# A change to a kernel

A Trainium2 kernel in Tile for eight cores. Each change is traced through the code before it is run; then its result is given, and at the end why.

## The reference

~~~python
import numpy as np
import jax
import jax.numpy as jnp
def _softmax(x, axis=-1):
    return jax.nn.softmax(x, axis=axis)
def _gelu(x):
    return jax.nn.gelu(x, approximate=True)
def _silu(x):
    return jax.nn.silu(x)
def _sigmoid(x):
    return jax.nn.sigmoid(x)
def _layernorm(x, axis=-1, eps=1e-05):
    m = jnp.mean(x, axis=axis, keepdims=True)
    v = jnp.var(x, axis=axis, keepdims=True)
    return (x - m) / jnp.sqrt(v + eps)
def _scatter_add(tgt, idx, src, axis=0):
    return tgt.at[idx].add(src)
def _segment_sum(src, seg, n):
    return jax.ops.segment_sum(src, seg, n)
kernel_name = 'mk_sandwich_d1_jaxref_r8_631e5f'
def setup_float32(seed: int=0):
    np.random.seed(seed)
    _w = jnp.asarray
    def _L0_attn_setup():
        import jax, jax.numpy as jnp
        import numpy as np
        B, N, E, HD = (4, 256, 256, 128)
        E2 = 2 * E
        EPS = 1e-06
        key = jax.random.key(0)
        ks = jax.random.split(key, 7)
        s = 0.02
        return {'x': jax.random.normal(ks[0], (B, N, E), dtype=jnp.float32), 'Wq1': jax.random.normal(ks[1], (E, HD), dtype=jnp.float32) * s, 'Wq2': jax.random.normal(ks[2], (HD, E2), dtype=jnp.float32) * s, 'Wk1': jax.random.normal(ks[3], (E, HD), dtype=jnp.float32) * s, 'Wk2': jax.random.normal(ks[4], (HD, E2), dtype=jnp.float32) * s, 'Wv': jax.random.normal(ks[5], (E, E2), dtype=jnp.float32) * s, 'Wo': jax.random.normal(ks[6], (E2, E), dtype=jnp.float32) * s, 'norm_w': jnp.ones((E2,), dtype=jnp.float32)}
    _L0_attn_in = _L0_attn_setup()
    def _L0_ffn_setup():
        import jax, jax.numpy as jnp
        import numpy as np
        N_BLOCKS = 6
        DIM = 256
        HIDDEN = 4 * DIM
        LN_EPS = 1e-05
        W_SCALE = 0.02
        def _block(x, w1, b1, w2, b2):
            h = jax.nn.gelu(jnp.einsum('bsd,hd->bsh', x, w1) + b1, approximate=False)
            return jnp.einsum('bsh,dh->bsd', h, w2) + b2 + x
        def _layernorm(x, g, b):
            mu = jnp.mean(x, axis=-1, keepdims=True)
            var = jnp.mean(jnp.square(x - mu), axis=-1, keepdims=True)
            return (x - mu) * jax.lax.rsqrt(var + LN_EPS) * g + b
        key = jax.random.key(0)
        ks = jax.random.split(key, 4)
        x = jax.random.normal(ks[0], (4, 256, DIM), dtype=jnp.float32)
        W1 = jax.random.normal(ks[1], (N_BLOCKS, HIDDEN, DIM), dtype=jnp.float32) * W_SCALE
        B1 = jnp.zeros((N_BLOCKS, HIDDEN), dtype=jnp.float32)
        W2 = jax.random.normal(ks[2], (N_BLOCKS, DIM, HIDDEN), dtype=jnp.float32) * W_SCALE
        B2 = jnp.zeros((N_BLOCKS, DIM), dtype=jnp.float32)
        LN_G = jnp.ones((N_BLOCKS - 1, DIM), dtype=jnp.float32)
        LN_B = jnp.zeros((N_BLOCKS - 1, DIM), dtype=jnp.float32)
        return {'x': x, 'W1': W1, 'B1': B1, 'W2': W2, 'B2': B2, 'LN_G': LN_G, 'LN_B': LN_B}
    _L0_ffn_in = _L0_ffn_setup()
    _d = {'L0_attn_x': _L0_attn_in['x'], 'L0_attn_Wq1': _L0_attn_in['Wq1'], 'L0_attn_Wq2': _L0_attn_in['Wq2'], 'L0_attn_Wk1': _L0_attn_in['Wk1'], 'L0_attn_Wk2': _L0_attn_in['Wk2'], 'L0_attn_Wv': _L0_attn_in['Wv'], 'L0_attn_Wo': _L0_attn_in['Wo'], 'L0_attn_norm_w': _L0_attn_in['norm_w'], 'L0_ffn_W1': _L0_ffn_in['W1'], 'L0_ffn_B1': _L0_ffn_in['B1'], 'L0_ffn_W2': _L0_ffn_in['W2'], 'L0_ffn_B2': _L0_ffn_in['B2'], 'L0_ffn_LN_G': _L0_ffn_in['LN_G'], 'L0_ffn_LN_B': _L0_ffn_in['LN_B']}
    _x0 = _d['L0_attn_x']
    _d['L0_attn_x'] = jax.random.normal(jax.random.fold_in(jax.random.key(0), 1), (4, 512, 256), dtype=_x0.dtype)
    del _x0
    return _d
def reference_float32(L0_attn_x, L0_attn_Wq1, L0_attn_Wq2, L0_attn_Wk1, L0_attn_Wk2, L0_attn_Wv, L0_attn_Wo, L0_attn_norm_w, L0_ffn_W1, L0_ffn_B1, L0_ffn_W2, L0_ffn_B2, L0_ffn_LN_G, L0_ffn_LN_B):
    def _L0_attn_ref(x, Wq1, Wq2, Wk1, Wk2, Wv, Wo, norm_w):
        import jax, jax.numpy as jnp
        import numpy as np
        B, N, E, HD = (4, 256, 256, 128)
        E2 = 2 * E
        EPS = 1e-06
        q = jax.nn.silu(x @ Wq1 @ Wq2)
        log_f_raw = x @ Wk1 @ Wk2
        v = x @ Wv
        f = jax.nn.sigmoid(log_f_raw)
        log_f = jax.nn.log_sigmoid(f)
        a = jnp.exp(log_f)
        k = 1.0 - a
        def combine(c1, c2):
            a1, b1 = c1
            a2, b2 = c2
            return (a1 * a2, a2 * b1 + b2)
        _, h = jax.lax.associative_scan(combine, (a, k * v), axis=1)
        out = q * h
        out = out * jax.lax.rsqrt(jnp.mean(out * out, axis=-1, keepdims=True) + EPS)
        out = out * norm_w
        return out @ Wo
    def _L0_ffn_ref(x, W1, B1, W2, B2, LN_G, LN_B):
        import jax, jax.numpy as jnp
        import numpy as np
        N_BLOCKS = 6
        DIM = 256
        HIDDEN = 4 * DIM
        LN_EPS = 1e-05
        W_SCALE = 0.02
        def _block(x, w1, b1, w2, b2):
            h = jax.nn.gelu(jnp.einsum('bsd,hd->bsh', x, w1) + b1, approximate=False)
            return jnp.einsum('bsh,dh->bsd', h, w2) + b2 + x
        def _layernorm(x, g, b):
            mu = jnp.mean(x, axis=-1, keepdims=True)
            var = jnp.mean(jnp.square(x - mu), axis=-1, keepdims=True)
            return (x - mu) * jax.lax.rsqrt(var + LN_EPS) * g + b
        for i in range(N_BLOCKS):
            x = _block(x, W1[i], B1[i], W2[i], B2[i])
            if i < N_BLOCKS - 1:
                x = _layernorm(x, LN_G[i], LN_B[i])
        return x
    x = L0_attn_x
    x = x + _layernorm(_L0_attn_ref(_layernorm(x, axis=-1), L0_attn_Wq1, L0_attn_Wq2, L0_attn_Wk1, L0_attn_Wk2, L0_attn_Wv, L0_attn_Wo, L0_attn_norm_w), axis=-1)
    x = x + _layernorm(_L0_ffn_ref(_layernorm(x, axis=-1), L0_ffn_W1, L0_ffn_B1, L0_ffn_W2, L0_ffn_B2, L0_ffn_LN_G, L0_ffn_LN_B), axis=-1)
    return x
_drawn_inputs = setup_float32
def setup_float32(seed=0):
    import zlib
    import numpy as np
    out = dict(_drawn_inputs(seed))
    spreads = {'L0_attn_norm_w': (1.0, 0.2),
     'L0_ffn_B1': (0.0, 0.1),
     'L0_ffn_B2': (0.0, 0.1),
     'L0_ffn_LN_G': (1.0, 0.2),
     'L0_ffn_LN_B': (0.0, 0.1)}
    factors = {'L0_attn_Wk1': 6.352, 'L0_attn_Wk2': 6.374}
    for name, (base, spread) in spreads.items():
        noise = np.random.default_rng([zlib.crc32(name.encode()), seed]).standard_normal(out[name].shape)
        drawn = base * np.exp(spread * noise) if base else spread * noise
        out[name] = jnp.asarray(drawn.astype(out[name].dtype))
    for name, factor in factors.items():
        out[name] = (out[name] * factor).astype(out[name].dtype)
    return out
def setup_inputs():
    return {k: jnp.asarray(v).astype(jnp.bfloat16) for k, v in setup_float32(0).items()}
def reference(**inputs):
    out = reference_float32(**{k: v.astype(jnp.float32) for k, v in inputs.items()})
    return jax.tree.map(lambda v: v.astype(jnp.bfloat16), out)
~~~

## The kernel

This version passes the check below.

~~~python
import numpy as np
import concourse.bass as bass
from concourse import mybir
from concourse.masks import make_identity
AF = mybir.ActivationFunctionType
ALU = mybir.AluOpType
BF = mybir.dt.bfloat16
F32 = mybir.dt.float32
CORES = ("core_a", "core_b", "hbm")
HALO = 96
NT = HALO + 256
D = 256
NB = 6
def input_shard_spec():
    return {
        "L0_attn_x": (("core_a", "core_b"), None, None),
        "L0_ffn_W1": (None, CORES, None),
        "L0_ffn_W2": (None, None, CORES),
    }
def kernel(tc, ins, outs):
    nc = tc.nc
    groups = [list(range(8))]
    x = ins["L0_attn_x"]
    out = outs[0]
    mask_src = nc.inline_tensor(
        np.concatenate([np.zeros((128, 1)), np.ones((128, 1))]).astype(np.float32), name="halo_mask")
    with (
        tc.sbuf_pool(name="const", bufs=1) as cp,
        tc.sbuf_pool(name="work", bufs=2) as wp,
        tc.psum_pool(name="ps", bufs=2) as pp,
    ):
        def ph(dtype=F32, name="h"):
            return pp.tile([128, 2, 512], F32, tag="h", name=name)
        def py(name="y"):
            return pp.tile([128, 512], F32, tag="y", name=name)
        def pt(dtype=F32, name="t"):
            return pp.tile([128, 512 if dtype == F32 else 1024], dtype, tag="t", name=name)
        half = nc.sync.partition_id() % 2
        x_sb = cp.tile([128, 2, D], BF, name="x_sb")
        x_h = cp.tile([128, D], BF, name="x_h")
        mask = cp.tile([128, 1], F32, name="mask")
        nc.sync.dma_start(out=x_sb[:], in_=x[0, bass.ds(half * 256, 256), :].rearrange("(t p) d -> p t d", p=128))
        nc.sync.dma_start(out=x_h[0:HALO, :], in_=x[0, bass.ds(half * (256 - HALO), HALO), :])
        nc.sync.dma_start(out=mask[:], in_=mask_src[bass.ds(half * 128, 128), :])
        w1s = cp.tile([128, NB, D], BF, name="w1s")
        w2s = cp.tile([128, 2, NB, 128], BF, name="w2s")
        nc.scalar.dma_start(out=w1s[:], in_=ins["L0_ffn_W1"].rearrange("n h d -> h n d"))
        for c in range(2):
            nc.scalar.dma_start(out=w2s[:, c], in_=ins["L0_ffn_W2"][:, c * 128:(c + 1) * 128, :].rearrange("n d h -> d n h"))
        wk1 = cp.tile([128, 2, 128], BF, name="wk1")
        wq1 = cp.tile([128, 2, 128], BF, name="wq1")
        wk2 = cp.tile([128, 512], BF, name="wk2")
        wq2 = cp.tile([128, 512], BF, name="wq2")
        wv = cp.tile([128, 2, 512], BF, name="wv")
        wo = cp.tile([128, 4, D], BF, name="wo")
        nc.sync.dma_start(out=wk1[:], in_=ins["L0_attn_Wk1"].rearrange("(c p) m -> p c m", p=128))
        nc.sync.dma_start(out=wk2[:], in_=ins["L0_attn_Wk2"][:, :])
        nc.sync.dma_start(out=wv[:], in_=ins["L0_attn_Wv"].rearrange("(c p) m -> p c m", p=128))
        nc.sync.dma_start(out=wq1[:], in_=ins["L0_attn_Wq1"].rearrange("(c p) m -> p c m", p=128))
        nc.sync.dma_start(out=wq2[:], in_=ins["L0_attn_Wq2"][:, :])
        nc.sync.dma_start(out=wo[:], in_=ins["L0_attn_Wo"].rearrange("(c p) m -> p c m", p=128))
        prm = cp.tile([128, 128], BF, name="prm")
        b2 = cp.tile([1, NB * D], BF, name="b2")
        nc.vector.memset(prm[:], 0.0)
        nc.sync.dma_start(out=prm[0:48, :], in_=ins["L0_ffn_B1"].rearrange("n (r p) -> (n r) p", p=128))
        nc.sync.dma_start(out=prm[48:58, :], in_=ins["L0_ffn_LN_G"].rearrange("n (r p) -> (n r) p", p=128))
        nc.sync.dma_start(out=prm[58:68, :], in_=ins["L0_ffn_LN_B"].rearrange("n (r p) -> (n r) p", p=128))
        nc.sync.dma_start(out=prm[68:72, :], in_=ins["L0_attn_norm_w"].rearrange("(r p) -> r p", p=128))
        nc.sync.dma_start(out=b2[:], in_=ins["L0_ffn_B2"].rearrange("(o n) d -> o (n d)", o=1))
        ident = cp.tile([128, 128], BF, name="ident")
        make_identity(nc, ident[:])
        nhalf = cp.tile([128, 1], F32, name="nhalf")
        nc.gpsimd.memset(nhalf[:], -0.5)
        ones = cp.tile([1, 128], BF, name="ones")
        nc.gpsimd.memset(ones[:], 1.0)
        def rstd_of(var_ap, eps, rows=128):
            r = wp.tile([128, 1], F32, name="rstd", bufs=4)
            ve = wp.tile([128, 1], F32, name="ve", bufs=4)
            nc.vector.tensor_scalar(ve[0:rows], var_ap, eps, None, op0=ALU.add)
            nc.gpsimd.tensor_tensor(r[0:rows], ve[0:rows], nhalf[0:rows], op=ALU.pow)
            return r
        def stats_of(src, rows=128):
            st = wp.tile([128, 6], F32, name="st", bufs=4)
            mv = wp.tile([128, 2], F32, name="mv", bufs=4)
            nc.vector.bn_stats(st[0:rows], src)
            nc.vector.bn_aggr(mv[0:rows], st[0:rows])
            return mv
        xnT = cp.tile([128, 2, NT], BF, name="xnT")
        tiles = [(x_h, HALO, 0), (x_sb[:, 0], 128, HALO), (x_sb[:, 1], 128, HALO + 128)]
        for j, (src, rows, col) in enumerate(tiles):
            src = src[0:rows, :]
            mv = stats_of(src, rows)
            r = rstd_of(mv[0:rows, 1:2], 1e-5, rows)
            if j == 0:
                rm = wp.tile([128, 1], F32, name="rm")
                nc.vector.tensor_tensor(rm[0:rows], r[0:rows], mask[0:rows], op=ALU.mult)
                r = rm
            xn = wp.tile([128, D], BF, name="xn", bufs=3)
            nc.vector.tensor_scalar(xn[0:rows], src, mv[0:rows, 0:1], r[0:rows], op0=ALU.subtract, op1=ALU.mult)
            p = pt(BF, name="xT")
            for c in range(2):
                nc.tensor.transpose(p[:, c * 128:c * 128 + rows], xn[0:rows, c * 128:(c + 1) * 128], ident[0:rows, 0:rows])
            nc.scalar.copy(xnT[:, :, col:col + rows], p[:, 0:256].rearrange("p (c t) -> p c t", c=2)[:, :, 0:rows])
        mineT = cp.tile([128, NB, 512], BF, name="mineT")
        pieces = [(0, 1), (1, 1), (2, 2), (4, 2)]
        every = [cp.tile([128, 8, n * 512], BF, name=f"every{i}") for i, n in pieces]
        def w_of(i):
            for (s, n), e in zip(pieces, every):
                if s <= i < s + n:
                    return e[:, :, (i - s) * 512:(i - s + 1) * 512]
        for i in range(NB):
            p = pt(BF, name="wT")
            for c in range(2):
                nc.tensor.transpose(p[:, c * 128:(c + 1) * 128], w1s[:, i, c * 128:(c + 1) * 128], ident[:])
            for c in range(2):
                nc.tensor.transpose(p[:, 256 + c * 128:256 + (c + 1) * 128], w2s[:, c, i, :], ident[:])
            nc.scalar.copy(mineT[:, i, :], p[:, 0:512])
        with tc.collective(replica_groups=groups, shared_outs=[e[:] for e in every], sems=4) as cc:
            for k, (s, n) in enumerate(pieces):
                cc.remote_dma_broadcast_einops(
                    every[k][:], mineT[:, s:s + n, :].rearrange("p n f -> p (n f)"), remote_sem=cc.sems[k],
                    repeat="R p f -> S p R f")
            for k in range(4):
                cc.wait_inc(cc.sems[k], 16, acquire=[every[k][:]])
        pc = cp.tile([128, 72], F32, name="pc")
        p = pt(BF, name="pT")
        nc.tensor.transpose(p[:, 0:128], prm[:], ident[:])
        nc.vector.tensor_copy(pc[:], p[:, 0:72])
        wos = cp.tile([128, 4, D], BF, name="wos")
        negw = cp.tile([128, 4], F32, name="negw")
        nc.vector.tensor_scalar(negw[:], pc[:, 68:72], -1.0, None, op0=ALU.mult)
        k1T = cp.tile([128, NT], BF, name="k1T")
        q1T = cp.tile([128, 256], BF, name="q1T")
        p = py(name="k1p")
        for c in range(2):
            nc.tensor.matmul(p[:, 0:NT], wk1[:, c], xnT[:, c, :], start=c == 0, stop=c == 1)
        nc.vector.tensor_copy(k1T[:], p[:, 0:NT])
        p = py(name="q1p")
        for c in range(2):
            nc.tensor.matmul(p[:, 0:256], wq1[:, c], xnT[:, c, HALO:NT], start=c == 0, stop=c == 1)
        nc.vector.tensor_copy(q1T[:], p[:, 0:256])
        oT = cp.tile([128, 4, 256], BF, name="oT")
        for c in range(4):
            cs = slice(c * 128, (c + 1) * 128)
            kv_ps = ph(name="kvp")
            nc.tensor.matmul(kv_ps[:, 0, 0:NT], wk2[:, cs], k1T[:], start=True, stop=True)
            for e in range(2):
                nc.tensor.matmul(kv_ps[:, 1, 0:NT], wv[:, e, cs], xnT[:, e, :], start=e == 0, stop=e == 1)
            q_ps = py(name="qp")
            nc.tensor.matmul(q_ps[:, 0:256], wq2[:, cs], q1T[:], start=True, stop=True)
            f = wp.tile([128, NT], F32, name="f")
            a = wp.tile([128, NT], F32, name="a")
            kv = wp.tile([128, NT], F32, name="kv")
            h = wp.tile([128, NT], BF, name="hscan")
            sq = wp.tile([128, 256], F32, name="sq")
            q = wp.tile([128, 256], BF, name="q")
            nc.scalar.activation(f[:], kv_ps[:, 0, 0:NT], AF.Sigmoid)
            nc.scalar.activation(a[:], f[:], AF.Sigmoid)
            nc.scalar.activation(sq[:], q_ps[:, 0:256], AF.Sigmoid)
            nc.vector.scalar_tensor_tensor(kv[:], a[:], 1.0, kv_ps[:, 1, 0:NT], op0=ALU.subtract, op1=ALU.mult)
            nc.vector.tensor_tensor_scan(h[:], a[:], kv[:], 0.0, op0=ALU.mult, op1=ALU.add)
            nc.vector.tensor_tensor(q[:], sq[:], q_ps[:, 0:256], op=ALU.mult)
            nc.vector.tensor_tensor(oT[:, c, :], q[:], h[:, HALO:NT], op=ALU.mult)
        for c in range(4):
            nc.vector.tensor_scalar(wos[:, c], wo[:, c], negw[:, c:c + 1], None, op0=ALU.mult)
        x1 = [None, None]
        xT = [None, None]
        def to_T(xn, gi):
            p = pt(BF, name="xnp")
            for c in range(2):
                nc.tensor.transpose(p[:, c * 128:(c + 1) * 128], xn[:, c * 128:(c + 1) * 128], ident[:])
            t = wp.tile([128, 2, 128], BF, name="xT", bufs=4)
            if gi is None:
                nc.vector.tensor_copy(t[:].rearrange("p c t -> p (c t)"), p[:, 0:256])
            else:
                for c in range(2):
                    g = pc[:, 48 + gi * 2 + c:49 + gi * 2 + c]
                    b = pc[:, 58 + gi * 2 + c:59 + gi * 2 + c]
                    if c == 0:
                        nc.vector.tensor_scalar(t[:, c], p[:, 0:128], g, b, op0=ALU.mult, op1=ALU.add)
                    else:
                        nc.scalar.activation(t[:, c], p[:, 128:256], AF.Identity, scale=g, bias=b)
            return t
        def attn_out(j):
            js = slice(j * 128, (j + 1) * 128)
            p = py(name="att")
            for c in range(4):
                nc.tensor.matmul(p[:, 0:256], oT[:, c, js], wos[:, c], start=c == 0, stop=c == 3)
            g = pt(name="gram")
            for c in range(4):
                nc.tensor.matmul(g[:, 0:128], oT[:, c, js], oT[:, c, js], start=c == 0, stop=c == 3)
            junk = wp.tile([128, 128], F32, name="junk")
            ms = wp.tile([128, 1], F32, name="ms")
            nc.vector.tensor_tensor_reduce(junk[:], g[:, 0:128], ident[:], op0=ALU.mult, op1=ALU.add,
                                           scale=1.0, scalar=0.0, accum_out=ms[:])
            mv = stats_of(p[:, 0:256])
            v2 = wp.tile([128, 1], F32, name="v2")
            nc.vector.scalar_tensor_tensor(v2[:], ms[:], 1e-5 / 512, mv[:, 1:2], op0=ALU.mult, op1=ALU.add)
            r = rstd_of(v2[:], 1e-11)
            z = wp.tile([128, D], F32, name="z")
            nc.vector.tensor_scalar(z[:], p[:, 0:256], mv[:, 0:1], r[:], op0=ALU.subtract, op1=ALU.mult)
            xo = cp.tile([128, D], F32, name=f"x1_{j}")
            nc.vector.tensor_tensor(xo[:], z[:], x_sb[:, j], op=ALU.add)
            x1[j] = xo
            mv = stats_of(xo[:])
            r = rstd_of(mv[:, 1:2], 1e-5)
            xn = wp.tile([128, D], BF, name="xnf", bufs=3)
            nc.vector.tensor_scalar(xn[:], xo[:], mv[:, 0:1], r[:], op0=ALU.subtract, op1=ALU.mult)
            xT[j] = to_T(xn, None)
        def ffn(i, j):
            w = w_of(i)
            hp = ph(name="hp")
            hv = hp[:].rearrange("p b (c t) -> p (b c) t", c=4)
            t = xT[j]
            hT = wp.tile([128, 8, 128], BF, name="hT")
            for r in range(8):
                for c in range(2):
                    nc.tensor.matmul(hv[:, r], w[:, r, c * 128:(c + 1) * 128], t[:, c], start=c == 0, stop=c == 1)
            for r in range(8):
                nc.scalar.activation(hT[:, r], hv[:, r], AF.Gelu, bias=pc[:, i * 8 + r:i * 8 + r + 1])
            y = py(name="yf")
            nc.tensor.matmul(y[:, 0:256], ones[:], b2[:, i * D:(i + 1) * D], start=True, stop=False)
            for c in range(2):
                nc.tensor.matmul(y[:, c * 128:(c + 1) * 128], t[:, c], ident[:], start=False, stop=False)
            for r in range(8):
                nc.tensor.matmul(y[:, 0:256], hT[:, r], w[:, r, 256:512], start=False, stop=r == 7)
            return y
        def ln(i, j, y):
            mv = stats_of(y[:, 0:256])
            r = rstd_of(mv[:, 1:2], 1e-5)
            xn = wp.tile([128, D], BF, name="xnf", bufs=3)
            nc.vector.tensor_scalar(xn[:], y[:, 0:256], mv[:, 0:1], r[:], op0=ALU.subtract, op1=ALU.mult)
            xT[j] = to_T(xn, i)
        o_mine = cp.tile([128, 2, D], BF, name="o_mine")
        o_all = [cp.tile([128, 8, D], BF, name=f"o_all{j}") for j in range(2)]
        def final(j, y):
            mv = stats_of(y[:, 0:256])
            r = rstd_of(mv[:, 1:2], 1e-5)
            z = wp.tile([128, D], F32, name="z")
            nc.vector.tensor_scalar(z[:], y[:, 0:256], mv[:, 0:1], r[:], op0=ALU.subtract, op1=ALU.mult)
            nc.vector.tensor_tensor(o_mine[:, j], z[:], x1[j][:], op=ALU.add)
        for j in range(2):
            attn_out(j)
        for i in range(NB):
            for j in range(2):
                y = ffn(i, j)
                if i < NB - 1:
                    ln(i, j, y)
                else:
                    final(j, y)
        with tc.collective(replica_groups=groups, shared_outs=[o[:] for o in o_all], sems=2) as cc:
            for j in range(2):
                cc.remote_dma_broadcast_einops(o_all[j][:], o_mine[:, j], remote_sem=cc.sems[j], repeat="R p f -> S p R f")
            for j in range(2):
                cc.wait_inc(cc.sems[j], 16, acquire=[o_all[j][:]])
        ov = out.rearrange("b (h t p) d -> t p (b h) d", t=2, p=128)
        for j in range(2):
            nc.sync.dma_start(out=ov[j], in_=o_all[j][:])
~~~

## The check

Each version is built for the chip and then run in the instruction-level simulator with its race detector on. The run must end, and the outputs must be finite and agree with the reference within bounds. A version can fail by a data race, a semaphore race, a deadlock, NaN or inf, wrong values, a read of memory that it has not written, or a refusal by the build. The simulator fills memory that was never written with NaN and refuses most reads of bytes that still belong to an earlier tile. Tile gives a tile its slot at its first write; tiles of one tag take their slots in the order in which the code first writes them, while other ready work may be reordered; a deadlock over slots is found when the kernel is built.

## Change 1, to the kernel above

~~~diff
--- before.py
+++ after.py
@@ -16,7 +16,9 @@
         "L0_attn_x": (("core_a", "core_b"), None, None),
         "L0_ffn_W1": (None, CORES, None),
         "L0_ffn_W2": (None, None, CORES),
+        "L0_ffn_B1": (None, CORES),
     }
+PW = 514
 def kernel(tc, ins, outs):
     nc = tc.nc
     groups = [list(range(8))]
@@ -29,7 +31,7 @@
         tc.sbuf_pool(name="work", bufs=2) as wp,
         tc.psum_pool(name="ps", bufs=2) as pp,
     ):
-        def ph(dtype=F32, name="h"):
+        def ph(name="h"):
             return pp.tile([128, 2, 512], F32, tag="h", name=name)
         def py(name="y"):
             return pp.tile([128, 512], F32, tag="y", name=name)
@@ -39,96 +41,90 @@
         x_sb = cp.tile([128, 2, D], BF, name="x_sb")
         x_h = cp.tile([128, D], BF, name="x_h")
         mask = cp.tile([128, 1], F32, name="mask")
-        nc.sync.dma_start(out=x_sb[:], in_=x[0, bass.ds(half * 256, 256), :].rearrange("(t p) d -> p t d", p=128))
-        nc.sync.dma_start(out=x_h[0:HALO, :], in_=x[0, bass.ds(half * (256 - HALO), HALO), :])
-        nc.sync.dma_start(out=mask[:], in_=mask_src[bass.ds(half * 128, 128), :])
         w1s = cp.tile([128, NB, D], BF, name="w1s")
         w2s = cp.tile([128, 2, NB, 128], BF, name="w2s")
-        nc.scalar.dma_start(out=w1s[:], in_=ins["L0_ffn_W1"].rearrange("n h d -> h n d"))
-        for c in range(2):
-            nc.scalar.dma_start(out=w2s[:, c], in_=ins["L0_ffn_W2"][:, c * 128:(c + 1) * 128, :].rearrange("n d h -> d n h"))
         wk1 = cp.tile([128, 2, 128], BF, name="wk1")
         wq1 = cp.tile([128, 2, 128], BF, name="wq1")
         wk2 = cp.tile([128, 512], BF, name="wk2")
         wq2 = cp.tile([128, 512], BF, name="wq2")
         wv = cp.tile([128, 2, 512], BF, name="wv")
         wo = cp.tile([128, 4, D], BF, name="wo")
-        nc.sync.dma_start(out=wk1[:], in_=ins["L0_attn_Wk1"].rearrange("(c p) m -> p c m", p=128))
-        nc.sync.dma_start(out=wk2[:], in_=ins["L0_attn_Wk2"][:, :])
+        prm = cp.tile([32, 128], BF, name="prm")
+        bbc = cp.tile([128, 5 * D], BF, name="bbc")
+        brow = cp.tile([128, NB * D], BF, name="brow")
+        nc.vector.memset(prm[:], 0.0)
+        nc.vector.memset(brow[:].bitcast(F32), 0.0)
+        nc.sync.dma_start(out=x_sb[:], in_=x[0, bass.ds(half * 256, 256), :].rearrange("(t p) d -> p t d", p=128))
+        nc.sync.dma_start(out=x_h[0:HALO, :], in_=x[0, bass.ds(half * (256 - HALO), HALO), :])
+        nc.sync.dma_start(out=mask[:], in_=mask_src[bass.ds(half * 128, 128), :])
+        nc.scalar.dma_start(out=wk1[:], in_=ins["L0_attn_Wk1"].rearrange("(c p) m -> p c m", p=128))
+        nc.scalar.dma_start(out=wk2[:], in_=ins["L0_attn_Wk2"][:, :])
+        nc.scalar.dma_start(out=prm[6:16, :], in_=ins["L0_ffn_LN_G"].rearrange("n (r p) -> (n r) p", p=128))
+        nc.scalar.dma_start(out=prm[16:20, :], in_=ins["L0_attn_norm_w"].rearrange("(r p) -> r p", p=128))
+        nc.scalar.dma_start(out=prm[0:6, :], in_=ins["L0_ffn_B1"][:, :])
         nc.sync.dma_start(out=wv[:], in_=ins["L0_attn_Wv"].rearrange("(c p) m -> p c m", p=128))
         nc.sync.dma_start(out=wq1[:], in_=ins["L0_attn_Wq1"].rearrange("(c p) m -> p c m", p=128))
         nc.sync.dma_start(out=wq2[:], in_=ins["L0_attn_Wq2"][:, :])
+        nc.sync.dma_start(out=w1s[:], in_=ins["L0_ffn_W1"].rearrange("n h d -> h n d"))
+        for c in range(2):
+            nc.sync.dma_start(out=w2s[:, c], in_=ins["L0_ffn_W2"][:, c * 128:(c + 1) * 128, :].rearrange("n d h -> d n h"))
+        nc.sync.dma_start(out=bbc[:], in_=ins["L0_ffn_LN_B"].rearrange("(o n) d -> o (n d)", o=1).partition_broadcast(128))
+        nc.sync.dma_start(out=brow[0:1, :], in_=ins["L0_ffn_B2"].rearrange("(o n) d -> o (n d)", o=1))
+        nc.sync.dma_start(out=brow[1:2, D:], in_=ins["L0_ffn_LN_B"].rearrange("(o n) d -> o (n d)", o=1))
         nc.sync.dma_start(out=wo[:], in_=ins["L0_attn_Wo"].rearrange("(c p) m -> p c m", p=128))
-        prm = cp.tile([128, 128], BF, name="prm")
-        b2 = cp.tile([1, NB * D], BF, name="b2")
-        nc.vector.memset(prm[:], 0.0)
-        nc.sync.dma_start(out=prm[0:48, :], in_=ins["L0_ffn_B1"].rearrange("n (r p) -> (n r) p", p=128))
-        nc.sync.dma_start(out=prm[48:58, :], in_=ins["L0_ffn_LN_G"].rearrange("n (r p) -> (n r) p", p=128))
-        nc.sync.dma_start(out=prm[58:68, :], in_=ins["L0_ffn_LN_B"].rearrange("n (r p) -> (n r) p", p=128))
-        nc.sync.dma_start(out=prm[68:72, :], in_=ins["L0_attn_norm_w"].rearrange("(r p) -> r p", p=128))
-        nc.sync.dma_start(out=b2[:], in_=ins["L0_ffn_B2"].rearrange("(o n) d -> o (n d)", o=1))
         ident = cp.tile([128, 128], BF, name="ident")
         make_identity(nc, ident[:])
         nhalf = cp.tile([128, 1], F32, name="nhalf")
         nc.gpsimd.memset(nhalf[:], -0.5)
-        ones = cp.tile([1, 128], BF, name="ones")
-        nc.gpsimd.memset(ones[:], 1.0)
-        def rstd_of(var_ap, eps, rows=128):
+        quarter = cp.tile([128, 1], F32, name="quarter")
+        nc.gpsimd.memset(quarter[:], 0.25)
+        hlf = cp.tile([128, 1], F32, name="hlf")
+        nc.gpsimd.memset(hlf[:], 0.5)
+        ones2 = cp.tile([128, 128], BF, name="ones2")
+        nc.gpsimd.memset(ones2[:], 0.0)
+        nc.gpsimd.memset(ones2[0:2, :], 1.0)
+        warm = cp.tile([128, 1], F32, name="warm")
+        nc.scalar.activation(warm[:], hlf[:], AF.Silu)
+        stats = []
+        for k in range(4):
+            st = cp.tile([128, 9], F32, name=f"st{k}")
+            nc.gpsimd.memset(st[:, 6:8], 0.0)
+            nc.gpsimd.memset(st[:, 8:9], 256 * 1e-5)
+            stats.append(st)
+        scount = [0]
+        def rpow(v, rows=128):
             r = wp.tile([128, 1], F32, name="rstd", bufs=4)
-            ve = wp.tile([128, 1], F32, name="ve", bufs=4)
-            nc.vector.tensor_scalar(ve[0:rows], var_ap, eps, None, op0=ALU.add)
-            nc.gpsimd.tensor_tensor(r[0:rows], ve[0:rows], nhalf[0:rows], op=ALU.pow)
+            nc.gpsimd.tensor_tensor(r[0:rows], v, nhalf[0:rows], op=ALU.pow)
             return r
-        def stats_of(src, rows=128):
-            st = wp.tile([128, 6], F32, name="st", bufs=4)
+        def stats_of(src, rows=128, eps=True):
+            st = stats[scount[0] % 4]
+            scount[0] += 1
             mv = wp.tile([128, 2], F32, name="mv", bufs=4)
-            nc.vector.bn_stats(st[0:rows], src)
-            nc.vector.bn_aggr(mv[0:rows], st[0:rows])
+            nc.vector.bn_stats(st[0:rows, 0:6], src)
+            nc.vector.bn_aggr(mv[0:rows], st[0:rows, 0:9 if eps else 6])
             return mv
-        xnT = cp.tile([128, 2, NT], BF, name="xnT")
-        tiles = [(x_h, HALO, 0), (x_sb[:, 0], 128, HALO), (x_sb[:, 1], 128, HALO + 128)]
-        for j, (src, rows, col) in enumerate(tiles):
-            src = src[0:rows, :]
+        def normed(src, rows=128, msk=None):
             mv = stats_of(src, rows)
-            r = rstd_of(mv[0:rows, 1:2], 1e-5, rows)
-            if j == 0:
-                rm = wp.tile([128, 1], F32, name="rm")
-                nc.vector.tensor_tensor(rm[0:rows], r[0:rows], mask[0:rows], op=ALU.mult)
-                r = rm
+            r = rpow(mv[0:rows, 1:2], rows)
+            xc = wp.tile([128, D], BF, name="xc", bufs=3)
+            nc.vector.tensor_scalar(xc[0:rows], src, mv[0:rows, 0:1], None, op0=ALU.subtract)
             xn = wp.tile([128, D], BF, name="xn", bufs=3)
-            nc.vector.tensor_scalar(xn[0:rows], src, mv[0:rows, 0:1], r[0:rows], op0=ALU.subtract, op1=ALU.mult)
-            p = pt(BF, name="xT")
+            if msk is None:
+                nc.vector.tensor_scalar(xn[0:rows], xc[0:rows], r[0:rows], None, op0=ALU.mult)
+            else:
+                nc.vector.tensor_scalar(xn[0:rows], xc[0:rows], r[0:rows], msk, op0=ALU.mult, op1=ALU.mult)
+            return xn
+        def transposed(xn, rows=128):
+            p = pt(BF, name="xTp")
             for c in range(2):
                 nc.tensor.transpose(p[:, c * 128:c * 128 + rows], xn[0:rows, c * 128:(c + 1) * 128], ident[0:rows, 0:rows])
+            return p
+        xnT = cp.tile([128, 2, NT], BF, name="xnT")
+        tiles = [(x_sb[:, 0], 128, HALO, None), (x_sb[:, 1], 128, HALO + 128, None), (x_h, HALO, 0, mask)]
+        for j, (src, rows, col, msk) in enumerate(tiles):
+            xn = normed(src[0:rows, :], rows, None if msk is None else msk[0:rows])
+            p = transposed(xn, rows)
             nc.scalar.copy(xnT[:, :, col:col + rows], p[:, 0:256].rearrange("p (c t) -> p c t", c=2)[:, :, 0:rows])
-        mineT = cp.tile([128, NB, 512], BF, name="mineT")
-        pieces = [(0, 1), (1, 1), (2, 2), (4, 2)]
-        every = [cp.tile([128, 8, n * 512], BF, name=f"every{i}") for i, n in pieces]
-        def w_of(i):
-            for (s, n), e in zip(pieces, every):
-                if s <= i < s + n:
-                    return e[:, :, (i - s) * 512:(i - s + 1) * 512]
-        for i in range(NB):
-            p = pt(BF, name="wT")
-            for c in range(2):
-                nc.tensor.transpose(p[:, c * 128:(c + 1) * 128], w1s[:, i, c * 128:(c + 1) * 128], ident[:])
-            for c in range(2):
-                nc.tensor.transpose(p[:, 256 + c * 128:256 + (c + 1) * 128], w2s[:, c, i, :], ident[:])
-            nc.scalar.copy(mineT[:, i, :], p[:, 0:512])
-        with tc.collective(replica_groups=groups, shared_outs=[e[:] for e in every], sems=4) as cc:
-            for k, (s, n) in enumerate(pieces):
-                cc.remote_dma_broadcast_einops(
-                    every[k][:], mineT[:, s:s + n, :].rearrange("p n f -> p (n f)"), remote_sem=cc.sems[k],
-                    repeat="R p f -> S p R f")
-            for k in range(4):
-                cc.wait_inc(cc.sems[k], 16, acquire=[every[k][:]])
-        pc = cp.tile([128, 72], F32, name="pc")
-        p = pt(BF, name="pT")
-        nc.tensor.transpose(p[:, 0:128], prm[:], ident[:])
-        nc.vector.tensor_copy(pc[:], p[:, 0:72])
-        wos = cp.tile([128, 4, D], BF, name="wos")
-        negw = cp.tile([128, 4], F32, name="negw")
-        nc.vector.tensor_scalar(negw[:], pc[:, 68:72], -1.0, None, op0=ALU.mult)
         k1T = cp.tile([128, NT], BF, name="k1T")
         q1T = cp.tile([128, 256], BF, name="q1T")
         p = py(name="k1p")
@@ -139,8 +135,50 @@
         for c in range(2):
             nc.tensor.matmul(p[:, 0:256], wq1[:, c], xnT[:, c, HALO:NT], start=c == 0, stop=c == 1)
         nc.vector.tensor_copy(q1T[:], p[:, 0:256])
+        pc = cp.tile([128, 32], F32, name="pc")
+        gd = cp.tile([128, 10, 128], BF, name="gd")
+        negw = cp.tile([128, 4], F32, name="negw")
+        wos = cp.tile([128, 4, D], BF, name="wos")
+        def params():
+            p = pt(BF, name="pT")
+            nc.tensor.transpose(p[:, 0:32], prm[:], ident[0:32, 0:32])
+            nc.vector.tensor_copy(pc[:], p[:, 0:32])
+            nc.vector.tensor_scalar(negw[:], pc[:, 16:20], -0.5, None, op0=ALU.mult)
+        mineT = cp.tile([128, NB, PW], BF, name="mineT")
+        pieces = [(0, 1), (1, 1), (2, 2), (4, 2)]
+        every = [cp.tile([128, 8, n * PW], BF, name=f"every{i}") for i, n in pieces]
+        def w_of(i):
+            for (s, n), e in zip(pieces, every):
+                if s <= i < s + n:
+                    return e[:, :, (i - s) * PW:(i - s + 1) * PW]
+        def prep(i):
+            p = pt(BF, name="wT")
+            for c in range(2):
+                nc.tensor.transpose(p[:, c * 128:(c + 1) * 128], w1s[:, i, c * 128:(c + 1) * 128], ident[:])
+            for c in range(2):
+                nc.tensor.transpose(p[:, 256 + c * 128:256 + (c + 1) * 128], w2s[:, c, i, :], ident[:])
+            bias = mineT[:, i, 512:514].bitcast(F32)
+            if i == 0:
+                nc.scalar.copy(mineT[:, i, 0:512], p[:, 0:512])
+                nc.vector.tensor_copy(bias, pc[:, 0:1])
+            else:
+                nc.scalar.copy(mineT[:, i, 256:512], p[:, 256:512])
+                for c in range(2):
+                    g = pc[:, 4 + i * 2 + c:5 + i * 2 + c]
+                    nc.vector.tensor_scalar(mineT[:, i, c * 128:(c + 1) * 128], p[:, c * 128:(c + 1) * 128], g, None, op0=ALU.mult)
+                junk = wp.tile([128, D], BF, name="junkb")
+                nc.vector.tensor_tensor_reduce(junk[:], w1s[:, i, :], bbc[:, (i - 1) * D:i * D], op0=ALU.mult, op1=ALU.add,
+                                               scale=1.0, scalar=pc[:, i:i + 1], accum_out=bias)
+                for c in range(2):
+                    g = pc[:, 4 + i * 2 + c:5 + i * 2 + c]
+                    nc.vector.tensor_scalar(gd[:, (i - 1) * 2 + c], ident[:], g, None, op0=ALU.mult)
+        def send(cc, k):
+            s, n = pieces[k]
+            cc.remote_dma_broadcast_einops(
+                every[k][:], mineT[:, s:s + n, :].rearrange("p n f -> p (n f)"), remote_sem=cc.sems[k],
+                repeat="R p f -> S p R f")
         oT = cp.tile([128, 4, 256], BF, name="oT")
-        for c in range(4):
+        def att_c(c):
             cs = slice(c * 128, (c + 1) * 128)
             kv_ps = ph(name="kvp")
             nc.tensor.matmul(kv_ps[:, 0, 0:NT], wk2[:, cs], k1T[:], start=True, stop=True)
@@ -149,38 +187,47 @@
             q_ps = py(name="qp")
             nc.tensor.matmul(q_ps[:, 0:256], wq2[:, cs], q1T[:], start=True, stop=True)
             f = wp.tile([128, NT], F32, name="f")
+            f2 = wp.tile([128, NT], F32, name="f2")
             a = wp.tile([128, NT], F32, name="a")
             kv = wp.tile([128, NT], F32, name="kv")
             h = wp.tile([128, NT], BF, name="hscan")
-            sq = wp.tile([128, 256], F32, name="sq")
             q = wp.tile([128, 256], BF, name="q")
-            nc.scalar.activation(f[:], kv_ps[:, 0, 0:NT], AF.Sigmoid)
-            nc.scalar.activation(a[:], f[:], AF.Sigmoid)
-            nc.scalar.activation(sq[:], q_ps[:, 0:256], AF.Sigmoid)
-            nc.vector.scalar_tensor_tensor(kv[:], a[:], 1.0, kv_ps[:, 1, 0:NT], op0=ALU.subtract, op1=ALU.mult)
+            nc.scalar.activation(f[:], kv_ps[:, 0, 0:NT], AF.Tanh, scale=0.5)
+            nc.scalar.activation(f2[:], f[:], AF.Tanh, scale=0.25, bias=quarter[:])
+            if c % 2:
+                nc.vector.tensor_scalar(a[:], f2[:], 0.5, 0.5, op0=ALU.mult, op1=ALU.add)
+            else:
+                nc.scalar.activation(a[:], f2[:], AF.Identity, scale=0.5, bias=hlf[:])
+            nc.scalar.activation(q[:], q_ps[:, 0:256], AF.Silu)
+            nc.vector.scalar_tensor_tensor(kv[:], f2[:], 1.0, kv_ps[:, 1, 0:NT], op0=ALU.subtract, op1=ALU.mult)
             nc.vector.tensor_tensor_scan(h[:], a[:], kv[:], 0.0, op0=ALU.mult, op1=ALU.add)
-            nc.vector.tensor_tensor(q[:], sq[:], q_ps[:, 0:256], op=ALU.mult)
-            nc.vector.tensor_tensor(oT[:, c, :], q[:], h[:, HALO:NT], op=ALU.mult)
+            eng = nc.vector if c == 3 else nc.gpsimd
+            eng.tensor_tensor(oT[:, c, :], q[:], h[:, HALO:NT], op=ALU.mult)
+        with tc.collective(replica_groups=groups, shared_outs=[e[:] for e in every], sems=4) as cc:
+            params()
+            prep(0)
+            send(cc, 0)
+            prep(1)
+            send(cc, 1)
+            for c in range(4):
+                att_c(c)
+            prep(2)
+            prep(3)
+            send(cc, 2)
+            prep(4)
+            prep(5)
+            send(cc, 3)
+            for k in range(4):
+                cc.wait_inc(cc.sems[k], 16, acquire=[every[k][:]])
         for c in range(4):
             nc.vector.tensor_scalar(wos[:, c], wo[:, c], negw[:, c:c + 1], None, op0=ALU.mult)
         x1 = [None, None]
         xT = [None, None]
-        def to_T(xn, gi):
-            p = pt(BF, name="xnp")
-            for c in range(2):
-                nc.tensor.transpose(p[:, c * 128:(c + 1) * 128], xn[:, c * 128:(c + 1) * 128], ident[:])
+        def to_xT(j, xn):
+            p = transposed(xn)
             t = wp.tile([128, 2, 128], BF, name="xT", bufs=4)
-            if gi is None:
-                nc.vector.tensor_copy(t[:].rearrange("p c t -> p (c t)"), p[:, 0:256])
-            else:
-                for c in range(2):
-                    g = pc[:, 48 + gi * 2 + c:49 + gi * 2 + c]
-                    b = pc[:, 58 + gi * 2 + c:59 + gi * 2 + c]
-                    if c == 0:
-                        nc.vector.tensor_scalar(t[:, c], p[:, 0:128], g, b, op0=ALU.mult, op1=ALU.add)
-                    else:
-                        nc.scalar.activation(t[:, c], p[:, 128:256], AF.Identity, scale=g, bias=b)
-            return t
+            nc.vector.tensor_copy(t[:].rearrange("p c t -> p (c t)"), p[:, 0:256])
+            xT[j] = t
         def attn_out(j):
             js = slice(j * 128, (j + 1) * 128)
             p = py(name="att")
@@ -189,63 +236,57 @@
             g = pt(name="gram")
             for c in range(4):
                 nc.tensor.matmul(g[:, 0:128], oT[:, c, js], oT[:, c, js], start=c == 0, stop=c == 3)
+            mv = stats_of(p[:, 0:256], eps=False)
             junk = wp.tile([128, 128], F32, name="junk")
             ms = wp.tile([128, 1], F32, name="ms")
             nc.vector.tensor_tensor_reduce(junk[:], g[:, 0:128], ident[:], op0=ALU.mult, op1=ALU.add,
-                                           scale=1.0, scalar=0.0, accum_out=ms[:])
-            mv = stats_of(p[:, 0:256])
+                                           scale=1.0, scalar=2048e-6, accum_out=ms[:])
             v2 = wp.tile([128, 1], F32, name="v2")
-            nc.vector.scalar_tensor_tensor(v2[:], ms[:], 1e-5 / 512, mv[:, 1:2], op0=ALU.mult, op1=ALU.add)
-            r = rstd_of(v2[:], 1e-11)
+            nc.vector.scalar_tensor_tensor(v2[:], ms[:], 1e-5 / 2048, mv[:, 1:2], op0=ALU.mult, op1=ALU.add)
+            r = rpow(v2[:])
             z = wp.tile([128, D], F32, name="z")
-            nc.vector.tensor_scalar(z[:], p[:, 0:256], mv[:, 0:1], r[:], op0=ALU.subtract, op1=ALU.mult)
+            nc.vector.tensor_scalar(z[:], p[:, 0:256], mv[:, 0:1], None, op0=ALU.subtract)
             xo = cp.tile([128, D], F32, name=f"x1_{j}")
-            nc.vector.tensor_tensor(xo[:], z[:], x_sb[:, j], op=ALU.add)
+            nc.vector.scalar_tensor_tensor(xo[:], z[:], r[:], x_sb[:, j], op0=ALU.mult, op1=ALU.add)
             x1[j] = xo
-            mv = stats_of(xo[:])
-            r = rstd_of(mv[:, 1:2], 1e-5)
-            xn = wp.tile([128, D], BF, name="xnf", bufs=3)
-            nc.vector.tensor_scalar(xn[:], xo[:], mv[:, 0:1], r[:], op0=ALU.subtract, op1=ALU.mult)
-            xT[j] = to_T(xn, None)
-        def ffn(i, j):
-            w = w_of(i)
-            hp = ph(name="hp")
-            hv = hp[:].rearrange("p b (c t) -> p (b c) t", c=4)
-            t = xT[j]
-            hT = wp.tile([128, 8, 128], BF, name="hT")
-            for r in range(8):
-                for c in range(2):
-                    nc.tensor.matmul(hv[:, r], w[:, r, c * 128:(c + 1) * 128], t[:, c], start=c == 0, stop=c == 1)
-            for r in range(8):
-                nc.scalar.activation(hT[:, r], hv[:, r], AF.Gelu, bias=pc[:, i * 8 + r:i * 8 + r + 1])
-            y = py(name="yf")
-            nc.tensor.matmul(y[:, 0:256], ones[:], b2[:, i * D:(i + 1) * D], start=True, stop=False)
-            for c in range(2):
-                nc.tensor.matmul(y[:, c * 128:(c + 1) * 128], t[:, c], ident[:], start=False, stop=False)
-            for r in range(8):
-                nc.tensor.matmul(y[:, 0:256], hT[:, r], w[:, r, 256:512], start=False, stop=r == 7)
-            return y
-        def ln(i, j, y):
-            mv = stats_of(y[:, 0:256])
-            r = rstd_of(mv[:, 1:2], 1e-5)
-            xn = wp.tile([128, D], BF, name="xnf", bufs=3)
-            nc.vector.tensor_scalar(xn[:], y[:, 0:256], mv[:, 0:1], r[:], op0=ALU.subtract, op1=ALU.mult)
-            xT[j] = to_T(xn, i)
+            return normed(xo[:])
         o_mine = cp.tile([128, 2, D], BF, name="o_mine")
         o_all = [cp.tile([128, 8, D], BF, name=f"o_all{j}") for j in range(2)]
         def final(j, y):
             mv = stats_of(y[:, 0:256])
-            r = rstd_of(mv[:, 1:2], 1e-5)
+            r = rpow(mv[:, 1:2])
             z = wp.tile([128, D], F32, name="z")
-            nc.vector.tensor_scalar(z[:], y[:, 0:256], mv[:, 0:1], r[:], op0=ALU.subtract, op1=ALU.mult)
-            nc.vector.tensor_tensor(o_mine[:, j], z[:], x1[j][:], op=ALU.add)
-        for j in range(2):
-            attn_out(j)
-        for i in range(NB):
-            for j in range(2):
-                y = ffn(i, j)
+            nc.vector.tensor_scalar(z[:], y[:, 0:256], mv[:, 0:1], None, op0=ALU.subtract)
+            nc.vector.scalar_tensor_tensor(o_mine[:, j], z[:], r[:], x1[j][:], op0=ALU.mult, op1=ALU.add)
+        xn0 = attn_out(0)
+        to_xT(0, xn0)
+        pend = attn_out(1)
+        E = mybir.EngineType
+        with tc.manual_schedule(engines={E.PE, E.Activation, E.DVE}):
+            for s in range(2 * NB):
+                i, j = s // 2, s % 2
+                w = w_of(i)
+                hp = ph(name="hp")
+                hv = hp[:].rearrange("p b (c t) -> p (b c) t", c=4)
+                t = xT[j]
+                hT = wp.tile([128, 8, 128], BF, name="hT")
+                for r in range(8):
+                    for c in range(2):
+                        nc.tensor.matmul(hv[:, r], w[:, r, c * 128:(c + 1) * 128], t[:, c], start=c == 0, stop=c == 1)
+                for r in range(8):
+                    nc.scalar.activation(hT[:, r], hv[:, r], AF.Gelu, bias=w[:, r, 512:514].bitcast(F32))
+                y = py(name="yf")
+                nc.tensor.matmul(y[:, 0:256], ones2[:], brow[:, i * D:(i + 1) * D], start=True, stop=False)
+                for c in range(2):
+                    nc.tensor.matmul(y[:, c * 128:(c + 1) * 128], t[:, c], ident[:] if i == 0 else gd[:, (i - 1) * 2 + c],
+                                     start=False, stop=False)
+                for r in range(8):
+                    nc.tensor.matmul(y[:, 0:256], hT[:, r], w[:, r, 256:512], start=False, stop=r == 7)
+                    if r == 4 and pend is not None:
+                        to_xT(1 - j, pend)
+                        pend = None
                 if i < NB - 1:
-                    ln(i, j, y)
+                    pend = normed(y[:, 0:256])
                 else:
                     final(j, y)
         with tc.collective(replica_groups=groups, shared_outs=[o[:] for o in o_all], sems=2) as cc:
~~~

### Trace

1. Hunks in order.
- Spec: `L0_ffn_B1` is sharded on its hidden axis; `PW = 514` is added.
- Loads: reordered over the sync and scalar queues. `prm` shrinks to 32 rows; `bbc` and `brow` are new; `b2` is gone.
- Constants: `quarter`, `hlf`, `ones2`, `warm` and four persistent `st{k}` of 9 columns.
- Norm helpers: epsilon moves into `bn_aggr`; the subtract and the multiply are split through `xc`; the halo tile goes last.
- Weights: `prep` folds LN gain and bias into W1 and a bias word; `gd` holds diagonal gains; pieces are 514 wide.
- Attention: Tanh and Silu replace Sigmoid; the final product goes partly to GpSimd; the collective now surrounds this work.
- `attn_out`: new constants 2048e-6 and 1e-5 / 2048; in `params`, `negw` now takes -0.5.
- FFN: one loop of 12 under `manual_schedule`, with transposes placed inside the y group.

2. Parameter columns. B1 has 1024/8 = 128 columns per core, so `prm[0:6, :]` takes `[6, 128]`. LN_G fills rows 6..15 and norm_w rows 16..19; the memset covers rows 20..31. After the transpose into `p[:, 0:32]`, `pc[:, 4 + i*2 + c]` gives column 6 for i=1, c=0 and column 15 for i=5, c=1. `negw` reads 16:20. Every column has its writer.

3. Does the bias word stay aligned? In `mineT` it begins at byte (i*514 + 512)*2 = 1028i + 1024, always a multiple of 4. In `every`, block r of an n-block piece starts at r*n*1028 bytes, plus 1024 or 2052. The fp32 view is aligned, which is the start rule the Trainium skill gives for SBUF operands. i=0 is written by `tensor_copy(bias, pc[:, 0:1])`, the others by `accum_out=bias`. All 514 elements per block are therefore written: 0:512 by one copy at i=0, otherwise 0:256 by the two `tensor_scalar` multiplies and 256:512 by the copy; 512:514 by the bias.

4. Algebra of the fold. LN output is g·xn + b. W1 transposed has d on partitions, and `tensor_scalar(mineT..., g)` scales by g[d]. The bias is the sum over d of `w1s[:, i, :]` (partition h) times `bbc` (b broadcast over partitions) plus `pc[:, i]`, if `scalar` seeds the reduction. Both uses of the operand rest on that meaning; the unprinted definition decides it. The residual g·xn comes from `gd[:, (i-1)*2+c]`, indices 0..9 of 10; b comes from `brow[1:2, D:]`, 1280 columns, so block i reads LN_B[i-1]. At i=0 row 1 is zero from the memset. `ones2` has rows 0 and 1 set, so the product is row 0 plus row 1. All 128 rows of `brow` are written, so the K=128 product reads nothing stale.

5. The fp32 words travel as bf16 pairs. Could a low half look like a bf16 NaN? For i=1..5 yes, on some partitions. The broadcast copies the bytes and the reader is `w[:, r, 512:514].bitcast(F32)`, a finite fp32. No printed compute instruction reads columns 512:514 as bf16: the matmuls use 0:256 and 256:512. Whether a finite check applies to the DMA itself is not visible, so a small doubt remains.

6. Epsilon in `bn_aggr`. `st` holds six outputs of `bn_stats` for 256 elements, then 0, 0, 256e-5. If triples are count, mean and count·variance, an empty group adds 256e-5 to the sum and the variance gains 1e-5; the mean is untouched. Nine columns form three triples. The Trainium skill does not say what the triple is, but the constant is coherent with that form. In `attn_out`, `eps=False` reads only 0:6. Columns 6:9 are never rewritten and `bn_stats` writes 0:6 only, so reuse of `st{k}` every fourth call leaves them intact; Tile orders the tile's accesses.

7. Attention identities. `f` = tanh(x/2), so sigmoid(x)/2 = 0.25 + 0.25f, which is the argument of the second tanh; a = 0.5·f2 + 0.5 is the sigmoid of it. f2 - 1 = 2(a - 1), so h doubles with the old negative sign, and `negw` at -0.5 cancels both. The gram diagonal is 4·sum; with 2048e-6 added and 1e-5/2048 applied it equals 1e-5·(mean + 1e-6). The old pair 1e-5/512 and 1e-11 gives the same. Masked halo rows give xn = 0 and v = 0, hence kv = 0, as before.

8. Engines and memories. The operands of GpSimd's `tensor_tensor` calls are `q`, `h`, `oT`, `mv`, `v2`, `nhalf` and `r`: all SBUF, which respects the ban on GpSimd in PSUM. The new VectorE instructions with two SBUF tensors all start at partition 0, so the quadrant hang does not arise. `prep` lets ScalarE and VectorE read one bank of `p`; Tile serializes a same-bank pair of two engines. `kv_ps` is read by ScalarE in bank 0 and VectorE in bank 1.

9. PSUM: tags h, y, t take 2×2 + 2 + 2 = 8 banks, unchanged. In the FFN the y group opens with `start=True` over 0:256; the transposes at r == 4 go to tag t, another bank, so the open sum is not cleared.

10. Loop order by hand. s=0: `xT[0]` came from `to_xT(0, xn0)`; at r=4 `pend` (tile 1) becomes `xT[1]`; then `pend` = normed y of tile 0. s=1 uses `xT[1]` and writes `xT[0]`. s=10: `xT[0]` was written at s=9, `to_xT(1, pend)` runs, then `final(0)`. s=11 uses `xT[1]`; `pend` is None; `final(1)`. `t` is bound before the replacement. Is there a cycle under fixed order? DVE does copy(s), then norm(s); PE transposes at s need norm(s-1), earlier on DVE. y of s+2 needs norm(s), also earlier. Gelu(s) needs only the matmuls issued before it. With `xn` and `xc` at 3 slots and `xT` at 4, each slot's last reader precedes the reuse. No cycle.

11. Collective. The sends use `cc.sems[k]` with unchanged waits of 16; each `prep` write is to a block disjoint from earlier sends, and each send follows its own preps. Nothing before the waits reads `every`. `wos` and the FFN come after. Whether compute may stand inside the context is left out; no printed line forbids it.

12. `partition_broadcast(128)` is applied to a `[1, 1280]` view for a `[128, 1280]` tile. Its definition is not printed; the leading one-size axis fits a replaced partition axis. `junkb` is bf16, but the accumulation goes to an fp32 view, so a low-precision complaint has little to attach to.

13. Weighing. No step reaches a failure. Residual risks: builder acceptance of the broadcast view, the pointer seed, and the aggregated epsilon group. The riskiest access is the bias word in the broadcast, closed by `bias=w[:, r, 512:514].bitcast(F32)` at aligned, fully written bytes. Forecast: it passes.

Verdict before the run: it passes the check (chance of passing: 77 in 100).

### Result

The version produced NaN or inf.

~~~text
concourse.bass_interp.WorkerFailure: Worker process crashed during simulation: 1 (exit code 1), 2 (exit code 1), 3 (exit code 1), 6 (exit code 1), 7 (exit code 1), 8 (exit code 1)
Worker 1 raised bass_rust.NonfiniteError: mineT_221 has 1 nan elements, 0.0015199416342412452%
(The other workers' errors are in this exception's `raised`, and on stderr.)
~~~

## Trying a fix

Worker 1's message reports one NaN in `mineT_221`, and its percentage is 1 in 65792 = 128·514: one block, so not a two-block piece. Block 0's bias is bf16 data widened by `tensor_copy(pc[:], p[:, 0:32])`, with low halves zero. Block 1's is a full fp32 sum from `accum_out=bias`. The broadcast in `send(cc, 1)` reads `mineT` as bf16, and a low half can have all exponent bits set: the NaN that step 5 left as a doubt. The change's bf16 packing of fp32 words set it off; pieces 2 and 3 share the slip. The transfer needs a type in which every element is a real number. FP32 storage for `mineT` and `every` gives that at both ends, and keeps the bias exact and the matmul operands bf16.

~~~diff
--- before.py
+++ after.py
@@ -145,11 +145,12 @@
             nc.vector.tensor_copy(pc[:], p[:, 0:32])
             nc.vector.tensor_scalar(negw[:], pc[:, 16:20], -0.5, None, op0=ALU.mult)
-        mineT = cp.tile([128, NB, PW], BF, name="mineT")
+        mine_words = cp.tile([128, NB, PW // 2], F32, name="mineT")
+        mineT = mine_words[:].bitcast(BF)
         pieces = [(0, 1), (1, 1), (2, 2), (4, 2)]
-        every = [cp.tile([128, 8, n * PW], BF, name=f"every{i}") for i, n in pieces]
+        every = [cp.tile([128, 8, n * PW // 2], F32, name=f"every{i}") for i, n in pieces]
         def w_of(i):
             for (s, n), e in zip(pieces, every):
                 if s <= i < s + n:
-                    return e[:, :, (i - s) * PW:(i - s + 1) * PW]
+                    return e[:].bitcast(BF)[:, :, (i - s) * PW:(i - s + 1) * PW]
         def prep(i):
             p = pt(BF, name="wT")
@@ -176,5 +177,5 @@
             s, n = pieces[k]
             cc.remote_dma_broadcast_einops(
-                every[k][:], mineT[:, s:s + n, :].rearrange("p n f -> p (n f)"), remote_sem=cc.sems[k],
+                every[k][:], mine_words[:, s:s + n, :].rearrange("p n f -> p (n f)"), remote_sem=cc.sems[k],
                 repeat="R p f -> S p R f")
         oT = cp.tile([128, 4, 256], BF, name="oT")
~~~

Each transferred word is now either the finite bias or two finite bf16 weights; such a pair has the exponent of its upper weight, so it is finite in fp32 too. Blocks keep 1028 bytes, so space, offsets and the counts of 16 stay. The new risk is the narrowing bitcast, since the printed ones only widen. Numerics after the broadcast, such as the epsilon group, have not been shown to pass. Passing is likely. Chance of passing: 82 in 100.

The patched version passed the check.

The run confirms that the narrowing `bitcast(BF)` builds and that the folded bias, the epsilon group and the race checks pass; the patched version was not run on a chip. The patch keeps the whole change and adds no order. It moves the same bytes under another type, so it only quiets the check; no value was wrong.

## Why change 1 failed

The rule follows from the message: the source of a DMA, or of a broadcast like this one, is tested for non-finite elements in the dtype of the view through which it is read, even though it is only copied. An fp32 sum has arbitrary low 16 bits. Of 65536 patterns, 254 are bf16 NaNs, so 128 partitions give about 0.5 per core and block.

The earlier kernel sent the same slice form, but with weights only.

On a chip (not run) the broadcast copies bf16 to bf16 without a cast, which the Trainium skill's page on DMA describes as a memcpy by default, and Gelu reads the word as fp32, so only the checker objects.

The trace in hindsight. Step 5 stood at the fault and left it. It asked "Could a low half look like a bf16 NaN? For i=1..5 yes, on some partitions", then relied on "The broadcast copies the bytes" and on no compute instruction reading columns 512:514 as bf16. It ended on "a small doubt remains", without counting.

The check as stated fails on NaN or inf, and the `send` operand had dtype BF across all 514 columns. Five blocks of 128 sums, at 254 NaN patterns in 65536, give about 2.5 expected NaN elements per core, so a failure on some core was nearly certain if the DMA operand is tested.

Step 13 then wrote "No step reaches a failure", dropped that doubt from its residual risks, and closed the riskiest access with the final reader's view instead of the sender's. The patched version changes the sender's and the receiver's type and leaves that final view as it was. The recounts of steps 2, 3, 7 and 9 hold.

To carry over. When fp32 words are packed into a bf16 tile, check the dtype under which every DMA or broadcast reads them, and count the halves that form bf16 NaNs or infinities; the simulator tests the operand in the dtype of the view through which it is read.
